# Reciprocal square root of the layer norm: first refinement moved from the Pool engine to the Vector engine, with the schedules of Pool, Vector and Scalar shifted to match

A Trainium2 kernel in raw Bass, reviewed for correctness before it was run.

## The reference

~~~python
import numpy as np
import jax
import jax.numpy as jnp
def _softmax(x, axis=-1):
    return jax.nn.softmax(x, axis=axis)
def _gelu(x):
    return jax.nn.gelu(x, approximate=True)
def _silu(x):
    return jax.nn.silu(x)
def _sigmoid(x):
    return jax.nn.sigmoid(x)
def _layernorm(x, axis=-1, eps=1e-05):
    m = jnp.mean(x, axis=axis, keepdims=True)
    v = jnp.var(x, axis=axis, keepdims=True)
    return (x - m) / jnp.sqrt(v + eps)
def _scatter_add(tgt, idx, src, axis=0):
    return tgt.at[idx].add(src)
def _segment_sum(src, seg, n):
    return jax.ops.segment_sum(src, seg, n)
kernel_name = 'mk_gnn_resnorm_d1_gnn_r32_82b123'
def setup_inputs(seed: int=0):
    np.random.seed(seed)
    _w = jnp.asarray
    def _rec_inputs():
        import jax
        import jax.numpy as jnp
        _gk = jax.random.key(seed)
        x = -1.686e-05 + 1 * jax.random.normal(jax.random.fold_in(_gk, 1), (50000, 160), jnp.float32)
        src = jax.random.randint(jax.random.fold_in(_gk, 2), (50000,), 0, 50000, jnp.int32)
        dst = jnp.minimum((50000 * jax.random.uniform(jax.random.fold_in(_gk, 3), (50000,)) ** 2.0).astype(jnp.int32), 49999)
        _o = jnp.argsort(dst, stable=True)
        src = src[_o]
        dst = dst[_o]
        edge_attr_4 = -0.000107899 + 1.00008 * jax.random.normal(jax.random.fold_in(_gk, 12), (50000, 4), jnp.float32)
        edge_attr_8 = 0.000398945 + 1.00003 * jax.random.normal(jax.random.fold_in(_gk, 13), (50000, 8), jnp.float32)
        node_vec1 = jax.random.uniform(jax.random.fold_in(_gk, 14), (50000, 1), jnp.float32, 0.0, 1)
        return (x, src, dst, edge_attr_4, edge_attr_8, node_vec1)
    x, src, dst, edge_attr_4, edge_attr_8, node_vec1 = _rec_inputs()
    def _L0_gnn_setup():
        import jax, jax.numpy as jnp
        import numpy as np
        INV3 = 1.0 / np.sqrt(3.0)
        def _fctp(x_s, x_v, attr, w0, w1):
            s = x_s @ w0 * (1.0 / np.sqrt(x_s.shape[-1])) * attr
            v = jnp.einsum('nud,uw->nwd', x_v, w1) * (1.0 / np.sqrt(x_v.shape[-2])) * attr[..., None]
            return (s, v)
        key = jax.random.key(seed)
        ks = jax.random.split(key, 16)
        N, E = (50000, 25000)
        inp = {'node_input': jax.random.normal(ks[0], (N, 160), jnp.float32), 'node_attr': jnp.ones((N, 1), jnp.float32), 'edge_attr': jax.random.normal(ks[1], (E, 4), jnp.float32), 'edge_scalars': jax.random.normal(ks[2], (E, 8), jnp.float32), 'sc_w0': jax.random.normal(ks[3], (64, 64), jnp.float32), 'sc_w1': jax.random.normal(ks[4], (32, 32), jnp.float32), 'lin1_w0': jax.random.normal(ks[5], (64, 64), jnp.float32), 'lin1_w1': jax.random.normal(ks[6], (32, 32), jnp.float32), 'fc_w1': jax.random.normal(ks[7], (8, 64), jnp.float32), 'fc_w2': jax.random.normal(ks[8], (64, 192), jnp.float32), 'lin2_w0': jax.random.normal(ks[9], (96, 64), jnp.float32), 'lin2_w1': jax.random.normal(ks[10], (96, 32), jnp.float32), 'lin3_w': jax.random.normal(ks[11], (96, 1), jnp.float32), 'edge_src': jax.random.randint(ks[12], (E,), 0, N), 'edge_dst': jax.random.randint(ks[13], (E,), 0, N), 'num_neighbors': 16}
        return inp
    _L0_gnn_all = _L0_gnn_setup()
    _L0_gnn_in = {k: v for k, v in _L0_gnn_all.items() if k in ('sc_w0', 'sc_w1', 'lin1_w0', 'lin1_w1', 'fc_w1', 'fc_w2', 'lin2_w0', 'lin2_w1', 'lin3_w')}
    del _L0_gnn_all
    return {'x': x, 'src': src, 'dst': dst, 'edge_attr_4': edge_attr_4, 'edge_attr_8': edge_attr_8, 'node_vec1': node_vec1, 'L0_gnn_sc_w0': _L0_gnn_in['sc_w0'], 'L0_gnn_sc_w1': _L0_gnn_in['sc_w1'], 'L0_gnn_lin1_w0': _L0_gnn_in['lin1_w0'], 'L0_gnn_lin1_w1': _L0_gnn_in['lin1_w1'], 'L0_gnn_fc_w1': _L0_gnn_in['fc_w1'], 'L0_gnn_fc_w2': _L0_gnn_in['fc_w2'], 'L0_gnn_lin2_w0': _L0_gnn_in['lin2_w0'], 'L0_gnn_lin2_w1': _L0_gnn_in['lin2_w1'], 'L0_gnn_lin3_w': _L0_gnn_in['lin3_w']}
def reference(x, src, dst, edge_attr_4, edge_attr_8, node_vec1, L0_gnn_sc_w0, L0_gnn_sc_w1, L0_gnn_lin1_w0, L0_gnn_lin1_w1, L0_gnn_fc_w1, L0_gnn_fc_w2, L0_gnn_lin2_w0, L0_gnn_lin2_w1, L0_gnn_lin3_w):
    import jax
    import jax.numpy as jnp
    def _L0_gnn_ref(node_input, node_attr, edge_attr, edge_scalars, sc_w0, sc_w1, lin1_w0, lin1_w1, fc_w1, fc_w2, lin2_w0, lin2_w1, lin3_w, edge_src, edge_dst, num_neighbors):
        import jax, jax.numpy as jnp
        import numpy as np
        INV3 = 1.0 / np.sqrt(3.0)
        def _fctp(x_s, x_v, attr, w0, w1):
            s = x_s @ w0 * (1.0 / np.sqrt(x_s.shape[-1])) * attr
            v = jnp.einsum('nud,uw->nwd', x_v, w1) * (1.0 / np.sqrt(x_v.shape[-2])) * attr[..., None]
            return (s, v)
        N = node_input.shape[0]
        h = jax.nn.silu(edge_scalars @ fc_w1 * (1.0 / np.sqrt(8.0)))
        weight = h @ fc_w2 * (1.0 / np.sqrt(64.0))
        xs, xv = (node_input[:, :64], node_input[:, 64:].reshape(N, 32, 3))
        sc_s, sc_v = _fctp(xs, xv, node_attr, sc_w0, sc_w1)
        f_s, f_v = _fctp(xs, xv, node_attr, lin1_w0, lin1_w1)
        gs = f_s[edge_src]
        gv = f_v[edge_src]
        ys, yv = (edge_attr[:, :1], edge_attr[:, 1:])
        w1_, w2_ = (weight[:, :64], weight[:, 64:128])
        w3_, w4_ = (weight[:, 128:160], weight[:, 160:192])
        m0a = gs * ys * w1_
        m0b = jnp.sum(gv * yv[:, None, :], -1) * INV3 * w4_
        m1a = gs[..., None] * yv[:, None, :] * w2_[..., None]
        m1b = gv * ys[..., None] * w3_[..., None]
        E = m0a.shape[0]
        edge_feat = jnp.concatenate([m0a, m0b, m1a.reshape(E, 192), m1b.reshape(E, 96)], -1)
        mid = jax.ops.segment_sum(edge_feat, edge_dst, num_segments=N)
        mid = mid / np.sqrt(float(num_neighbors))
        mid_s, mid_v = (mid[:, :96], mid[:, 96:].reshape(N, 96, 3))
        c_s, c_v = _fctp(mid_s, mid_v, node_attr, lin2_w0, lin2_w1)
        conv = jnp.concatenate([c_s, c_v.reshape(N, -1)], -1)
        scfeat = jnp.concatenate([sc_s, sc_v.reshape(N, -1)], -1)
        angle = 0.1 * (mid_s @ lin3_w) * (1.0 / np.sqrt(96.0)) * node_attr
        return jnp.cos(angle) * scfeat + jnp.sin(angle) * conv
    x = _layernorm(x + _L0_gnn_ref(x, node_vec1, edge_attr_4, edge_attr_8, L0_gnn_sc_w0, L0_gnn_sc_w1, L0_gnn_lin1_w0, L0_gnn_lin1_w1, L0_gnn_fc_w1, L0_gnn_fc_w2, L0_gnn_lin2_w0, L0_gnn_lin2_w1, L0_gnn_lin3_w, src, dst, 16), axis=-1)
    return x
_drawn_inputs = setup_inputs
def setup_inputs(seed=0):
    import zlib
    import numpy as np
    out = dict(_drawn_inputs(seed))
    spreads = {}
    factors = {'edge_attr_4': 8.0,
     'edge_attr_8': 8.0,
     'L0_gnn_lin1_w0': 8.0,
     'L0_gnn_lin1_w1': 8.0,
     'L0_gnn_fc_w1': 8.0,
     'L0_gnn_fc_w2': 8.0,
     'L0_gnn_lin2_w0': 8.0,
     'L0_gnn_lin2_w1': 8.0,
     'L0_gnn_lin3_w': 8.0}
    for name, (base, spread) in spreads.items():
        noise = np.random.default_rng([zlib.crc32(name.encode()), seed]).standard_normal(out[name].shape)
        drawn = base * np.exp(spread * noise) if base else spread * noise
        out[name] = jnp.asarray(drawn.astype(out[name].dtype))
    for name, factor in factors.items():
        out[name] = (out[name] * factor).astype(out[name].dtype)
    return out
~~~

## The kernel before

This version passed the check below.

Parts that the change does not touch are left out, as marked.

~~~python
import concourse.bass as bass
from concourse import mybir
from contextlib import ExitStack
import math
import numpy as np
P = 128
NS, NV, MU = 64, 96, 32
ROW = NS + NV
ROWA = ROW + 1
NW = 2 * NS + 2 * MU
EDGE_S = 8
OUTW = ROWA + MU
G = 4
SPARE = 8
RING = 48
X_RING = 48
GATHER_SEMS = 16
AHEAD = 60
TAIL = 8
SLOTS = 4
CHUNK = 4
ROUNDS = 2
ZEROING = 3
BATCH = 7
LOADED = 3
STAGED = 4
Y_RING = 18
EPS = 1e-5
NEIGHBORS = 16.0
CONSTANTS = {
    "ident": (P, P), "weight": (P, 2 * P), "fc_w1": (2 * EDGE_S, 2 * NS), "fc_w2": (P, NW), "lin1_a": (P, ROW),
    "lin1_b": (NS, 2 * NS), "lin2_a": (P, NS + 1 + MU), "lin2_b": (P, OUTW), "sc_a": (P, ROW), "sc_b": (P, 2 * NS),
}
def batches_of(groups, first, last):
    sizes = first + [BATCH] * ((groups - sum(first) - sum(last)) // BATCH) + last
    starts = [sum(sizes[:b]) for b in range(len(sizes))]
    return list(zip(starts, sizes))
def wait(eng, sem, count):
    if count > 0:
        eng.wait_ge(sem, count)
def gnn_program(nc, xa, x_odd, x_last, src, dst, dst_rows, ea4, ea8t, constants, acc, out):
    fp32, i32 = mybir.dt.float32, mybir.dt.int32
    ALU, ACT = mybir.AluOpType, mybir.ActivationFunctionType
    NT = dst.shape[1]
    NPAIR = NT // 2
    NG = NT // G
    NODES = NT * P
    BATCHES = batches_of(NG, [2, BATCH - 2], [])
    NB = len(BATCHES)
    LOAD_OF = [(b, i) for b, (_, count) in enumerate(BATCHES) for i in range(count)]
    STATS = batches_of(NG, [], [4, BATCH - 4])
    NK = len(STATS)
    STAT_OF = [(k, i) for k, (_, count) in enumerate(STATS) for i in range(count)]
    REFINE = 10
    TAIL_FIRST, TAIL_MIDDLE = STATS[NK - 3][0], STATS[NK - 2][0]
    def after(k):
        g, count = STATS[k]
        return g + count
    def batch_rows(t, b):
        g, count = BATCHES[b]
        return t[g * G * P:(g + count) * G * P, :].rearrange("(p j) c -> p j c", p=P)
    ZEROS = acc.shape[0] // (SPARE * P)
    acc_z = acc.rearrange("(c p k) r -> c p (k r)", p=P, k=SPARE)
    with ExitStack() as ctx:
        def sb(name, shape, dt=fp32):
            return ctx.enter_context(nc.sbuf_tensor(name, shape, dt))
        def ps(name):
            return ctx.enter_context(nc.psum_tensor(name, [P, 512], fp32))
        def sem(name):
            return ctx.enter_context(nc.semaphore(name))
        constants_sb = sb("constants_sb", [P, constants.shape[1]])
        views, column = [], 0
        for rows, columns in CONSTANTS.values():
            views.append(constants_sb[0:rows, column:column + columns])
            column += columns
        ident_sb, weight_sb, fc_w1_sb, fc_w2_sb, lin1_a_sb, lin1_b_sb, lin2_a_sb, lin2_b_sb, sc_a_sb, sc_b_sb = views
        half_pi = sb("half_pi", [P, 1])
        dst_f = sb("dst_f", [P, NT])
        spare_row = sb("spare_row", [P, NT], i32)
        to_spare = sb("to_spare", [P, NT])
        ea4_sb = sb("ea4_sb", [P, NT, 4])
        src_sb = sb("src_sb", [P, NT], i32)
        row_sb = sb("row_sb", [P, NT], i32)
        dst_i = row_sb
        is_last = sb("is_last", [P, NT])
        dstrow_sb = sb("dstrow_sb", [P, ROUNDS, 2 * CHUNK + 1, P], i32)
        CS_COLUMNS = LOADED * BATCH * G * ROWA
        shared = sb("shared", [P, CS_COLUMNS + Y_RING * G * ROW])
        cs_sb = shared[:, 0:CS_COLUMNS].rearrange("p (b j c) -> p b j c", b=LOADED, c=ROWA)
        y_sb = shared[:, CS_COLUMNS:CS_COLUMNS + Y_RING * G * ROW].rearrange("p (s j c) -> p s j c", s=Y_RING, c=ROW)
        at = 0
        def edge(columns):
            nonlocal at
            at += columns
            return shared[:, at - columns:at]
        comb_sb = edge(RING * 2 * ROWA).rearrange("p (s j c) -> p s j c", s=RING, j=2)
        feat_sb = edge(SLOTS * 2 * OUTW).rearrange("p (s j c) -> p s j c", s=SLOTS, j=2)
# ... lines 98 to 107 left out
        same_sb = edge(SLOTS * 2 * 2 * P).rearrange("p (s j e) -> p s j e", s=SLOTS, j=2)
        junk_sb = edge(2 * 2 * P).rearrange("p (j e) -> p j e", j=2)
        later_cnt = edge(2 * 2).rearrange("p (s j) -> p s j", s=2)
        shift_sb = edge(2 * 2).rearrange("p (s j) -> p s j", s=2)
        e8_sb = edge(ROUNDS * CHUNK * P)[0:2 * EDGE_S, :].rearrange("p (s k e) -> p s k e", s=ROUNDS, k=CHUNK)
        XN_COLUMNS = LOADED * BATCH * G * ROWA
        x_shared = sb("x_shared", [P, XN_COLUMNS + LOADED * BATCH * G * (ROW - P)])
        xn_sb = x_shared[:, 0:XN_COLUMNS].rearrange("p (b j c) -> p b j c", b=LOADED, c=ROWA)
        xl_sb = x_shared[:, XN_COLUMNS:].rearrange("p (b c) -> p b c", b=LOADED)
        x_sb = x_shared[:, 0:X_RING * 2 * ROWA].rearrange("p (s c) -> p s c", s=X_RING)
        xnt_zeros = sb("xnt_zeros", [P, max(SPARE * ROWA, 2 * (G + 1) * P)])
        xnt_sb = xnt_zeros[:, 0:2 * (G + 1) * P].rearrange("p (s c) -> p s c", s=2)
        zeros = xnt_zeros[:, 0:SPARE * ROWA]
        NJ = BATCH * G
        angles = sb("angles", [P, 3, NJ])
        turns = sb("turns", [P, BATCH, G + 1])
        reduced = sb("reduced", [P, BATCH, G + 1])
        red = sb("red", [P, 2, NJ])
        redabs = sb("redabs", [P, NJ])
        trig = sb("trig", [P, 2, 2, NJ])
        trig_a = sb("trig_a", [P, 2, 2, NJ])
        stats = sb("stats", [P, 2, NJ, 9])
        mdiff = sb("mdiff", [P, NJ])
        mdiff2 = sb("mdiff2", [P, BATCH, G + 1])
        msum = sb("msum", [P, BATCH, G + 1])
        var = sb("var", [P, 2, NJ])
        guess = sb("guess", [P, 2, NJ])
        fix = sb("fix", [P, NJ])
        fix2 = sb("fix2", [P, NJ])
        root = sb("root", [P, NJ])
        rstd_mean = sb("rstd_mean", [P, STAGED, 2, NJ])
        shift = sb("shift", [P, STAGED, NJ])
        XTZ, FPT, OC, W = (ctx.enter_context(nc.psum_tensor(n, [P, 2, 512], fp32)) for n in ("XTZ", "FPT", "OC", "W"))
        XT, Z, F, PT, OUT, COMB = XTZ[:, 0, :], XTZ[:, 1, :], FPT[:, 0, :], FPT[:, 1, :], OC[:, 0, :], OC[:, 1, :]
        xnt_banks = (XTZ, FPT)
        sc_banks = (W, OC)
        consts = sem("consts")
        idx_in = sem("idx_in")
        zeroed_tile = sem("zeroed_tile")
        acc_zeroed = [sem(f"acc_zeroed{s}") for s in range(ZEROING)]
        prep = sem("prep")
        weights_scaled = sem("weights_scaled")
        gathered = [sem(f"gathered{s}") for s in range(GATHER_SEMS)]
        src_in = sem("src_in")
        e8_in = [sem(f"e8_in{s}") for s in range(ROUNDS)]
        dstrow_in = [sem(f"dstrow_in{s}") for s in range(ROUNDS)]
        scattered = [sem(f"scattered{j}") for j in range(2)]
        xt_ready, z_ready, f_ready, w_ready = sem("xt_ready"), sem("z_ready"), sem("f_ready"), sem("w_ready")
        prodt_ready, out_ready, comb_ready = sem("prodt_ready"), sem("out_ready"), sem("comb_ready")
        h_done, xt_copied, f_copied, pt_copied = sem("h_done"), sem("xt_copied"), sem("f_copied"), sem("pt_copied")
        out_copied, comb_copied = sem("out_copied"), sem("comb_copied")
        q_done, prod_done, feat_done = sem("q_done"), sem("prod_done"), sem("feat_done")
        same_done, row_done = sem("same_done"), sem("row_done")
        tm_done, ts_done, vq_done, cnt_done, spare_done = (sem(n) for n in ("tm_done", "ts_done", "vq_done", "cnt_done", "spare_done"))
        last_done = sem("last_done")
# ... lines 163 to 169 left out
        times_sine, x_added, y_done, stats_done = sem("times_sine"), sem("x_added"), sem("y_done"), sem("stats_done")
        moments, guess_done, refined, mean_done, shift_done = (
            sem(n) for n in ("moments", "guess_done", "refined", "mean_done", "shift_done"))
        norm_done, norm_pool, norm_dve = sem("norm_done"), sem("norm_pool"), sem("norm_dve")
        chain = sem("chain")
        block = ctx.enter_context(nc.Block())
        @block.sync
        def _(sp):
# ... lines 178 to 220 left out
            for b in range(LOADED, NB):
                load_x(b)
                load_acc(b)
                g, count = BATCHES[b - 1]
                while stores < g - BATCH - 5:
                    store(stores)
                    stores += 1
# ... lines 228 to 233 left out
        def _(pool):
            pool.memset(zeros[:, :], 0.0).then_inc(zeroed_tile, 1)
            pool.memset(half_pi[:, :], math.pi / 2).then_inc(prep, 1)
            pool.iota(spare_row[:, :], pattern=[[0, NPAIR], [P, 2]], base=NODES, channel_multiplier=1).then_inc(prep, 1)
            def gather(n):
# ... lines 239 to 250 left out
            def scatter(t):
# ... lines 252 to 257 left out
                pool.indirect_dma_start(
                    out=acc, out_offset=bass.IndirectOffsetOnAxis(ap=row_sb[:, t:t + 1], axis=0),
                    in_=comb_sb[:, k % RING, j, :], in_offset=None, compute_op=ALU.add,
                ).then_inc(scattered[j], 16)
            pool.wait_ge(src_in, 16)
# ... lines 263 to 269 left out
                if t < over:
                    for n in range(t * left // over, (t + 1) * left // over):
                        gather(2 * AHEAD + n)
            def multiply_angle(b):
                g, count = BATCHES[b]
                n, slot = count * G, b % LOADED
                pool.wait_ge(acc_in[slot], (b // LOADED + 1) * 16)
                pool.wait_ge(xn_in[slot], (b // LOADED + 1) * 16)
                if b:
                    pool.wait_ge(red_done, b)
                pool.tensor_tensor(out=angles[:, 0, 0:n], in0=cs_sb[:, slot, 0:n, ROW], in1=xn_sb[:, slot, 0:n, 0],
                                   op=ALU.mult).then_inc(multiplied, 1)
            def scale_trig(b):
                n = BATCHES[b][1] * G
                pool.wait_ge(trig_done, b + 1)
                if b >= 2:
                    over, groups = BATCHES[b - 2]
                    pool.wait_ge(y_done, over + groups)
                    pool.wait_ge(times_sine, over + groups)
                attr = xn_sb[:, b % LOADED, 0:n, 0]
                for h in range(2):
                    last = pool.tensor_tensor(out=trig_a[:, b % 2, h, 0:n], in0=trig[:, b % 2, h, 0:n], in1=attr, op=ALU.mult)
                last.then_inc(triga_done, 1)
            def root_of(k):
                n, at = STATS[k][1] * G, k * REFINE
                v, w, t, u, y = var[:, k % 2, 0:n], guess[:, k % 2, 0:n], fix[:, 0:n], fix2[:, 0:n], root[:, 0:n]
                c = math.sqrt(ROW)
                pool.wait_ge(guess_done, k + 1)
                if k >= STAGED:
                    pool.wait_ge(norm_done, after(k - STAGED))
                    pool.wait_ge(shift_done, k - STAGED + 1)
                if k:
                    pool.wait_ge(refined, at)
                pool.tensor_tensor(out=t, in0=w, in1=w, op=ALU.mult).then_inc(refined, 1)
                yield
                pool.wait_ge(refined, at + 1)
                pool.tensor_tensor(out=t, in0=t, in1=v, op=ALU.mult).then_inc(refined, 1)
                yield
                pool.wait_ge(refined, at + 2)
                pool.tensor_scalar(u, t, 0.375, -1.25, ALU.mult, ALU.add).then_inc(refined, 1)
                yield
                pool.wait_ge(refined, at + 3)
                pool.tensor_tensor(out=t, in0=t, in1=u, op=ALU.mult).then_inc(refined, 1)
                yield
                pool.wait_ge(refined, at + 4)
                pool.tensor_scalar(u, t, 1.0, 1.875, ALU.mult, ALU.add).then_inc(refined, 1)
                yield
                pool.wait_ge(refined, at + 5)
                pool.tensor_tensor(out=y, in0=w, in1=u, op=ALU.mult).then_inc(refined, 1)
                yield
                pool.wait_ge(refined, at + 6)
                pool.tensor_tensor(out=t, in0=y, in1=y, op=ALU.mult).then_inc(refined, 1)
                yield
                pool.wait_ge(refined, at + 7)
                pool.tensor_tensor(out=t, in0=t, in1=v, op=ALU.mult).then_inc(refined, 1)
                yield
                pool.wait_ge(refined, at + 8)
                pool.tensor_scalar(u, t, -0.5 * c, 1.5 * c, ALU.mult, ALU.add).then_inc(refined, 1)
                yield
                pool.wait_ge(refined, at + 9)
                pool.tensor_tensor(out=rstd_mean[:, k % STAGED, 0, 0:n], in0=y, in1=u, op=ALU.mult).then_inc(refined, 1)
                yield
            def conv_times_sine(g):
                b, i = LOAD_OF[g]
                rows = slice(i * G, (i + 1) * G)
                if i == 0:
                    pool.wait_ge(triga_done, b + 1)
                cs = cs_sb[:, b % LOADED, rows, 0:ROW]
                sine = trig_a[:, b % 2, 1, rows].rearrange("p (g o) -> p g o", o=1).to_broadcast([P, G, ROW])
                pool.tensor_tensor(out=cs, in0=cs, in1=sine, op=ALU.mult).then_inc(times_sine, 1)
            def add_x(g):
                b, i = LOAD_OF[g]
                rows = slice(i * G, (i + 1) * G)
                cs = cs_sb[:, b % LOADED, rows, 0:ROW]
                pool.wait_ge(times_sine, g + 1)
                pool.tensor_tensor(out=cs, in0=cs, in1=xn_sb[:, b % LOADED, rows, 1:ROWA], op=ALU.add).then_inc(x_added, 1)
            def normalize_tail(g):
                k, i = STAT_OF[g]
                pool.wait_ge(shift_done, k + 1)
                n, y = i * G + 3, y_sb[:, g % Y_RING, 3, :]
                pool.tensor_scalar(y, y, rstd_mean[:, k % STAGED, 0, n:n + 1], shift[:, k % STAGED, n:n + 1],
                                   ALU.mult, ALU.add).then_inc(norm_pool, 1)
            for b in range(2):
                multiply_angle(b)
                scale_trig(b)
            conv_times_sine(0)
            behind = iter(())
            for g in range(NG):
                b, i = LOAD_OF[g]
                count = BATCHES[b][1]
                for k in range(NK - 1):
                    if g == after(k) + 2:
                        behind = root_of(k)
                if i == min(5, count - 1) and b >= 1 and b + 1 < NB:
                    scale_trig(b + 1)
                if g + 1 < NG:
                    conv_times_sine(g + 1)
                next(behind, None)
                next(behind, None)
                add_x(g)
                if i == 2 and b + 1 < NB:
                    multiply_angle(b + 1)
                next(behind, None)
                next(behind, None)
            for _ in behind:
                pass
            for g in range(TAIL_FIRST, TAIL_MIDDLE):
                normalize_tail(g)
            for _ in root_of(NK - 1):
                pass
        @block.tensor
        def _(pe):
            pe.wait_ge(consts, 16)
            pe.wait_ge(weights_scaled, 1)
            def combine(t):
                e, j = t // 2, t % 2
                if j == 0:
# ... lines 387 to 487 left out
        def _(act):
# ... lines 489 to 494 left out
            def load_rows(c):
                wait(act, same_done, (c - ROUNDS + 1) * CHUNK)
                rows = dst_rows[2 * c * CHUNK:2 * (c + 1) * CHUNK + 1, :].rearrange("(o j) e -> o j e", o=1)
                act.dma_start(dstrow_sb[:, c % ROUNDS, :, :], rows.to_broadcast([P, 2 * CHUNK + 1, P])
                              ).then_inc(dstrow_in[c % ROUNDS], 16)
            def copy_combined(t):
# ... lines 501 to 508 left out
            CHUNKS = NPAIR // CHUNK
# ... lines 510 to 512 left out
            for k in range(-1, NPAIR + 4):
# ... lines 514 to 534 left out
                if a < NPAIR:
                    act.wait_ge(z_ready, a + 1)
                    wait(act, w_ready, a - 1)
                    nc.scalar.activation(h_sb[:, a % 2, :], Z[:, 0:P], ACT.Silu, scale=1.0 / math.sqrt(8.0)
                                         ).then_inc(h_done, 1)
                    act.wait_ge(xt_ready, a + 1)
# ... lines 541 to 553 left out
                if b >= 2:
                    act.wait_ge(triga_done, b - 1)
                nc.scalar.activation(redabs[:, 0:n], red[:, b % 2, 0:n], ACT.Abs).then_inc(abs_done, 1)
                nc.scalar.activation(trig[:, b % 2, 1, 0:n], red[:, b % 2, 0:n], ACT.Sin)
                act.wait_ge(abs_done, b + 1)
                nc.scalar.activation(trig[:, b % 2, 0, 0:n], redabs[:, 0:n], ACT.Sin,
                                     bias=half_pi[:, :], scale=-1.0).then_inc(trig_done, 1)
            def normalize(s):
                k, i = STAT_OF[s]
                act.wait_ge(shift_done, k + 1)
                y = y_sb[:, s % Y_RING, :, :]
                for j in range(G if s < TAIL_FIRST else 2):
                    n = i * G + j
                    last = nc.scalar.activation(y[:, j, :], y[:, j, :], ACT.Identity, bias=shift[:, k % STAGED, n:n + 1],
                                                scale=rstd_mean[:, k % STAGED, 0, n:n + 1])
                last.then_inc(norm_done, 1)
            copy_transposed(0)
            for b in range(2):
                sines(b)
            normalized, ready = 0, 0
            for g in range(NG):
                b, i = LOAD_OF[g]
                if g + 1 < NG:
                    copy_transposed(g + 1)
                for k in range(NK):
                    if g == after(k) + 5:
                        ready = after(k)
                if normalized < ready:
                    normalize(normalized)
                    normalized += 1
                if i == 4 and b + 1 < NB:
                    sines(b + 1)
            while normalized < NG:
                normalize(normalized)
                normalized += 1
        @block.vector
        def _(dve):
            dve.wait_ge(consts, 16)
            s64, s32 = 1.0 / math.sqrt(NS), 1.0 / math.sqrt(MU)
            s96 = 1.0 / math.sqrt(NS + MU) / math.sqrt(NEIGHBORS)
            for w, s in ((fc_w2_sb, s64), (lin1_a_sb[0:NV, :], s32), (lin1_a_sb[NV:P, :], s64), (lin1_b_sb, s64), (sc_a_sb[0:NV, :], s32), (sc_a_sb[NV:P, :], s64), (sc_b_sb, s64),
                         (lin2_a_sb, s96), (lin2_b_sb, s96)):
                last = nc.vector.tensor_scalar(w[:, :], w[:, :], s, None, ALU.mult)
            last.then_inc(chain, 1)
            dve.wait_ge(chain, 1)
            nc.vector.tensor_scalar(lin2_a_sb[0:NS, NS:NS + 1], lin2_a_sb[0:NS, NS:NS + 1], 0.1, None, ALU.mult)
            nc.vector.tensor_scalar(lin2_b_sb[NV:P, :], lin2_b_sb[NV:P, :], 1.0 / math.sqrt(3.0), None,
                                    ALU.mult).then_inc(chain, 1)
            dve.wait_ge(chain, 2)
            nc.vector.tensor_scalar(lin2_b_sb[NV:P, ROW:ROWA], lin2_b_sb[NV:P, ROW:ROWA], 0.1, None,
                                    ALU.mult).then_inc(weights_scaled, 1)
# ... lines 605 to 610 left out
            for k in range(NPAIR + 3):
                d = k - 3
                if d >= 0:
                    o = feat_sb[:, d % SLOTS, :, :]
                    dve.wait_ge(out_copied, d + 1)
                    nc.vector.tensor_tensor(
                        vq_sb[:, :, :, :],
                        o[:, :, ROWA:OUTW].rearrange("p j (c o) -> p j c o", o=1).to_broadcast([P, 2, MU, 3]),
                        q_sb[:, d % SLOTS, :, 1:4].rearrange("p j (o c) -> p j o c", o=1).to_broadcast([P, 2, MU, 3]),
                        ALU.mult).then_inc(vq_done, 1)
                    chunk = d // CHUNK
# ... lines 622 to 631 left out
                    nc.vector.tensor_tensor(o[:, :, 0:NV], o[:, :, 0:NV],
                                            vq_sb[:, :, :, :].rearrange("p j c o -> p j (c o)"),
                                            ALU.add).then_inc(feat_done, 1)
                    dve.wait_ge(same_done, d + 1)
                    for j in range(2):
                        last = nc.vector.tensor_tensor_reduce(
                            out=junk_sb[:, j, :], in0=same_sb[:, d % SLOTS, j, :], in1=weight_sb[:, :], scale=1.0,
                            scalar=0.0, op0=ALU.mult, op1=ALU.add, accum_out=later_cnt[:, d % 2, j:j + 1])
                    last.then_inc(cnt_done, 1)
                if k < NPAIR:
                    dve.wait_ge(gathered[k % GATHER_SEMS], (k // GATHER_SEMS + 1) * 32)
                    nc.vector.tensor_tensor(q_sb[:, k % SLOTS, :, :], ea4_sb[:, 2 * k:2 * k + 2, :],
                                            x_sb[:, k % X_RING, 0:2 * ROWA:2 * ROWA - 1].rearrange(
                                                "p (j o) -> p j o", o=1).to_broadcast([P, 2, 4]),
                                            ALU.mult).then_inc(q_done, 1)
                if d >= 0:
# ... lines 648 to 653 left out
                if k < NPAIR:
# ... lines 655 to 658 left out
                    nc.vector.tensor_tensor(tm_sb[:, :, :, :], f[:, :, NS:ROW].rearrange("p j (d c) -> p j d c", d=3),
                                            q[:, :, 1:4].rearrange("p j (d o) -> p j d o", o=1).to_broadcast([P, 2, 3, MU]),
                                            ALU.mult).then_inc(tm_done, 1)
                if d >= 0:
                    dve.wait_ge(spare_done, d + 1)
                    nc.vector.tensor_tensor(row_sb[:, 2 * d:2 * d + 2], shift_sb[:, d % 2, :],
                                            dst_f[:, 2 * d:2 * d + 2], ALU.add).then_inc(row_done, 1)
                if k < NPAIR:
                    dve.wait_ge(w_ready, k + 1)
                    wait(dve, prodt_ready, k - 1)
                    for j in range(2):
                        nc.vector.scalar_tensor_tensor(pa_sb[:, k % 2, j, 0:NS], f[:, j, 0:NS], q[:, j, 0:1],
                                                       w[:, j, 0:NS], ALU.mult, ALU.mult)
                    dve.wait_ge(tm_done, k + 1)
                    nc.vector.tensor_reduce(ts_sb[:, :, :], tm_sb[:, :, :, :].rearrange("p j d c -> p j c d"),
                                            mybir.AxisListType.X, ALU.add).then_inc(ts_done, 1)
                    for j in range(2):
                        nc.vector.scalar_tensor_tensor(
                            pb_sb[:, k % 2, j, 0:NV].rearrange("p (d c) -> p d c", d=3),
                            f[:, j, NS:ROW].rearrange("p (d c) -> p d c", d=3), q[:, j, 0:1],
                            w[:, j, 2 * NS:2 * NS + MU].rearrange("p (o c) -> p o c", o=1).to_broadcast([P, 3, MU]),
                            ALU.mult, ALU.mult)
                    nc.vector.tensor_tensor(pa_sb[:, k % 2, :, NS:P], f[:, :, 0:NS], w[:, :, NS:2 * NS], ALU.mult)
                    dve.wait_ge(ts_done, k + 1)
                    nc.vector.tensor_tensor(pb_sb[:, k % 2, :, NV:P], ts_sb[:, :, :], w[:, :, 2 * NS + MU:NW],
                                            ALU.mult).then_inc(prod_done, 1)
            C1 = 6.28125
            C2 = 2.0 * math.pi - C1
            MAGIC = 1.5 * 2.0 ** 23
            PI = 3.1415925
            ANGLE_LINKS, MOMENT_LINKS = 4, 5
            X = mybir.AxisListType.X
            def by_group(t, count):
                return t[:, 0:count * G].rearrange("p (i j) -> p i j", j=G)
            def angle(b):
                count = BATCHES[b][1]
                n, at = count * G, b * ANGLE_LINKS
                tu, rd = turns[:, 0:count, 0:G], reduced[:, 0:count, 0:G]
                dve.wait_ge(multiplied, b + 1)
                nc.vector.tensor_scalar(tu, by_group(angles[:, 0, :], count), 1.0 / (2.0 * math.pi), MAGIC,
                                        ALU.mult, ALU.add).then_inc(angled, 1)
                yield
                dve.wait_ge(angled, at + 1)
                nc.vector.tensor_scalar(by_group(angles[:, 1, :], count), tu, -MAGIC, -C1, ALU.add, ALU.mult).then_inc(angled, 1)
                yield
                nc.vector.tensor_scalar(by_group(angles[:, 2, :], count), tu, -MAGIC, -C2, ALU.add, ALU.mult).then_inc(angled, 1)
                yield
                dve.wait_ge(angled, at + 3)
                nc.vector.tensor_reduce(rd, angles[:, :, 0:n].rearrange("p k (i j) -> p i j k", j=G), X, ALU.add
                                        ).then_inc(angled, 1)
                yield
                dve.wait_ge(angled, at + ANGLE_LINKS)
                if b >= 2:
                    dve.wait_ge(trig_done, b - 1)
                nc.vector.tensor_scalar(by_group(red[:, b % 2, :], count), rd, -PI, PI, ALU.max, ALU.min).then_inc(red_done, 1)
                yield
            def moments_of(k):
                count = STATS[k][1]
                n, at = count * G, k * MOMENT_LINKS
                st, md2, ms = stats[:, k % 2, 0:n, :], mdiff2[:, 0:count, 0:G], msum[:, 0:count, 0:G]
                dve.wait_ge(stats_done, after(k))
                nc.vector.tensor_reduce(mdiff[:, 0:n], st[:, :, 1:5:3], X, ALU.subtract).then_inc(moments, 1)
                yield
                nc.vector.tensor_reduce(ms, st[:, :, 1:5:3].rearrange("p (i j) k -> p i j k", j=G), X, ALU.add).then_inc(moments, 1)
                yield
                dve.wait_ge(moments, at + 1)
                nc.vector.tensor_reduce(md2, by_group(mdiff, count).rearrange("p i (j o) -> p i j o", o=1).to_broadcast([P, count, G, 2]),
                                        X, ALU.mult).then_inc(moments, 1)
                yield
                dve.wait_ge(moments, at + 3)
                nc.vector.tensor_scalar(st[:, :, 8].rearrange("p (i j) -> p i j", j=G), md2, ROW / 4.0, ROW * EPS,
                                        ALU.mult, ALU.add).then_inc(moments, 1)
                yield
                dve.wait_ge(moments, at + 4)
                if k >= 2:
                    dve.wait_ge(refined, (k - 1) * REFINE)
                nc.vector.tensor_reduce(var[:, k % 2, 0:n], st[:, :, 2:9:3], X, ALU.add).then_inc(moments, 1)
                yield
                dve.wait_ge(moments, at + 5)
                nc.vector.tensor_scalar(guess[:, k % 2, 0:n].bitcast(i32), var[:, k % 2, 0:n].bitcast(i32),
                                        -0.5, 1597463007.0, ALU.mult, ALU.add).then_inc(guess_done, 1)
                yield
                if k >= STAGED:
                    dve.wait_ge(shift_done, k - STAGED + 1)
                nc.vector.tensor_scalar(by_group(rstd_mean[:, k % STAGED, 1, :], count), ms, -0.5, None, ALU.mult).then_inc(mean_done, 1)
                yield
            def mean_shift(k):
                n = STATS[k][1] * G
                dve.wait_ge(refined, (k + 1) * REFINE)
                dve.wait_ge(mean_done, k + 1)
                if k >= STAGED:
                    dve.wait_ge(norm_done, after(k - STAGED))
                nc.vector.tensor_reduce(shift[:, k % STAGED, 0:n], rstd_mean[:, k % STAGED, :, 0:n].rearrange("p r n -> p n r"),
                                        X, ALU.mult).then_inc(shift_done, 1)
            def y_tile(g, j):
                b, i = LOAD_OF[g]
                n = i * G + j
                if j == 0:
                    dve.wait_ge(sc_ready, g + 1)
                    dve.wait_ge(x_added, g + 1)
                    if i == 0:
                        dve.wait_ge(triga_done, b + 1)
                    if g >= Y_RING:
                        dve.wait_ge(stored[g % Y_RING], g // Y_RING * 16)
                tile = nc.vector.scalar_tensor_tensor(
                    y_sb[:, g % Y_RING, j, :], sc_banks[g % 2][:, j // 2, j % 2 * ROW:(j % 2 + 1) * ROW],
                    trig_a[:, b % 2, 0, n:n + 1], cs_sb[:, b % LOADED, n, 0:ROW], ALU.mult, ALU.add)
                if j == G - 1:
                    tile.then_inc(y_done, 1)
# ... lines 768 to 774 left out
            def normalize_tail(g, tiles):
                k, i = STAT_OF[g]
                dve.wait_ge(shift_done, k + 1)
                for j in tiles:
                    n = i * G + j
                    y = y_sb[:, g % Y_RING, j, :]
                    last = nc.vector.tensor_scalar(y, y, rstd_mean[:, k % STAGED, 0, n:n + 1], shift[:, k % STAGED, n:n + 1],
                                                   ALU.mult, ALU.add)
                last.then_inc(norm_dve, 1)
            for b in range(2):
                for _ in angle(b):
                    pass
            ahead, behind = iter(()), iter(())
            for g in range(NG + 1):
                if g < NG:
                    b, i = LOAD_OF[g]
                    if i == 3 and b + 1 < NB:
                        ahead = angle(b + 1)
                for k in range(NK - 1):
                    if g == after(k) + 1:
                        behind = moments_of(k)
                for j in range(G):
                    if g < NG:
                        y_tile(g, j)
                    next(behind, None)
                for j in range(G):
                    if g:
                        stats_tile(g - 1, j)
                    next(behind, None)
                    next(ahead, None)
                for _ in ahead:
                    pass
                for k in range(NK - 2):
                    if g == after(k) + 4:
                        mean_shift(k)
            for _ in behind:
                pass
            for _ in moments_of(NK - 1):
                pass
            mean_shift(NK - 2)
            for g in range(TAIL_FIRST, TAIL_MIDDLE):
                normalize_tail(g, (2,))
            mean_shift(NK - 1)
            for g in range(TAIL_MIDDLE, NG):
                normalize_tail(g, (2, 3))
def layouts(x, src, dst, edge_attr_4, edge_attr_8, node_vec1, sc_w0, sc_w1, lin1_w0, lin1_w1, fc_w1,
            fc_w2, lin2_w0, lin2_w1, lin3_w, tiles):
    n, e = x.shape[0], src.shape[0]
    rows = tiles * P
    f32 = np.float32
    xa = np.zeros((rows, ROWA), f32)
    xa[:n, 0], xa[:n, 1:1 + NV], xa[:n, 1 + NV:] = node_vec1[:, 0], x[:, NS:], x[:, :NS]
    src_p = np.zeros(rows, np.int32)
    src_p[:e] = src
    dst_p = np.full(rows, n, np.int32)
    dst_p[:e] = dst
    ea4 = np.zeros((rows, 4), f32)
    ea4[:e] = edge_attr_4
    ea8 = np.zeros((rows, EDGE_S), f32)
    ea8[:e] = edge_attr_8
    def by_component(w, rows_grouped, cols_grouped):
# ... lines 836 to 843 left out
        if cols_grouped:
            m = m.transpose(0, 2, 1)
        return np.ascontiguousarray(m.reshape(3 * u, 3 * c))
    lin2_a = np.zeros((P, NS + 1 + MU), f32)
    lin2_a[:NS, :NS] = lin2_w0[:NS]
# ... lines 849 to 860 left out
    def two_tiles(w):
        m = np.zeros((2 * w.shape[0], 2 * w.shape[1]), f32)
        m[:w.shape[0], :w.shape[1]] = m[w.shape[0]:, w.shape[1]:] = w
        return m
    order = np.arange(P)
    values = {
# ... lines 867 to 878 left out
    constants = np.concatenate([np.pad(values[name], ((0, P - shape[0]), (0, 0)))
                                for name, shape in CONSTANTS.items()], axis=1)
    return {
        "xa": xa,
        "x_odd": np.concatenate([xa[:, 1 + P:], xa[:, 1:1 + P], xa[:, :1]], axis=1),
# ... lines 884 to 892 left out
def kernel(x, src, dst, edge_attr_4, edge_attr_8, node_vec1, L0_gnn_sc_w0, L0_gnn_sc_w1, L0_gnn_lin1_w0,
# ... lines 894 to 902 left out
    args = {k: nc.dram_tensor(k, a.shape, mybir.dt.from_np(a.dtype), kind="ExternalInput").ap()
            for k, a in arrays.items()}
    args["acc"] = nc.dram_tensor("acc", [(tiles + SPARE) * P, ROWA], mybir.dt.float32, kind="Internal").ap()
    args["out"] = nc.dram_tensor("out", [tiles * P, ROW], mybir.dt.float32, kind="ExternalOutput").ap()
    gnn_program(nc, **args)
    r = run_bass_kernel_spmd(nc, [arrays], core_ids=[0])
    got = r.results[0]["out"][:n]
    return np.concatenate([got[:, NV:], got[:, :NV]], axis=1)
~~~

## The change

The inverse standard deviation starts from a bit-trick guess and is refined by a cubic-order step and then a Newton step. This version moves the cubic step onto the Vector engine as six more links of `moments_of`, built from squaring reduces and completing the square, so that Pool keeps only the four-link Newton step. `REFINE` drops from 10 to 4 and `MOMENT_LINKS` rises from 5 to 11. The start points of `root_of`, `mean_shift` and the Scalar engine's `normalize` move later because the root now becomes available later.

~~~diff
--- before.py
+++ after.py
@@ -50,9 +50,9 @@
     LOAD_OF = [(b, i) for b, (_, count) in enumerate(BATCHES) for i in range(count)]
     STATS = batches_of(NG, [], [4, BATCH - 4])
     NK = len(STATS)
     STAT_OF = [(k, i) for k, (_, count) in enumerate(STATS) for i in range(count)]
-    REFINE = 10
+    REFINE = 4
     TAIL_FIRST, TAIL_MIDDLE = STATS[NK - 3][0], STATS[NK - 2][0]
     def after(k):
         g, count = STATS[k]
         return g + count
@@ -129,13 +129,14 @@
         stats = sb("stats", [P, 2, NJ, 9])
         mdiff = sb("mdiff", [P, NJ])
         mdiff2 = sb("mdiff2", [P, BATCH, G + 1])
         msum = sb("msum", [P, BATCH, G + 1])
-        var = sb("var", [P, 2, NJ])
-        guess = sb("guess", [P, 2, NJ])
+        newton = sb("newton", [P, 2, 4, NJ])
+        centred = sb("centred", [P, BATCH, G + 1])
+        factors = sb("factors", [P, 2, 2, BATCH, G + 1])
         fix = sb("fix", [P, NJ])
         fix2 = sb("fix2", [P, NJ])
-        root = sb("root", [P, NJ])
+        root = sb("root", [P, 2, NJ])
         rstd_mean = sb("rstd_mean", [P, STAGED, 2, NJ])
         shift = sb("shift", [P, STAGED, NJ])
         XTZ, FPT, OC, W = (ctx.enter_context(nc.psum_tensor(n, [P, 2, 512], fp32)) for n in ("XTZ", "FPT", "OC", "W"))
         XT, Z, F, PT, OUT, COMB = XTZ[:, 0, :], XTZ[:, 1, :], FPT[:, 0, :], FPT[:, 1, :], OC[:, 0, :], OC[:, 1, :]
@@ -291,43 +292,25 @@
                     last = pool.tensor_tensor(out=trig_a[:, b % 2, h, 0:n], in0=trig[:, b % 2, h, 0:n], in1=attr, op=ALU.mult)
                 last.then_inc(triga_done, 1)
             def root_of(k):
                 n, at = STATS[k][1] * G, k * REFINE
-                v, w, t, u, y = var[:, k % 2, 0:n], guess[:, k % 2, 0:n], fix[:, 0:n], fix2[:, 0:n], root[:, 0:n]
+                v, t, u, y = newton[:, k % 2, 0, 0:n], fix[:, 0:n], fix2[:, 0:n], root[:, k % 2, 0:n]
                 c = math.sqrt(ROW)
                 pool.wait_ge(guess_done, k + 1)
                 if k >= STAGED:
                     pool.wait_ge(norm_done, after(k - STAGED))
                     pool.wait_ge(shift_done, k - STAGED + 1)
                 if k:
                     pool.wait_ge(refined, at)
-                pool.tensor_tensor(out=t, in0=w, in1=w, op=ALU.mult).then_inc(refined, 1)
+                pool.tensor_tensor(out=t, in0=y, in1=y, op=ALU.mult).then_inc(refined, 1)
                 yield
                 pool.wait_ge(refined, at + 1)
                 pool.tensor_tensor(out=t, in0=t, in1=v, op=ALU.mult).then_inc(refined, 1)
                 yield
                 pool.wait_ge(refined, at + 2)
-                pool.tensor_scalar(u, t, 0.375, -1.25, ALU.mult, ALU.add).then_inc(refined, 1)
+                pool.tensor_scalar(u, t, -0.5 * c, 1.5 * c, ALU.mult, ALU.add).then_inc(refined, 1)
                 yield
                 pool.wait_ge(refined, at + 3)
-                pool.tensor_tensor(out=t, in0=t, in1=u, op=ALU.mult).then_inc(refined, 1)
-                yield
-                pool.wait_ge(refined, at + 4)
-                pool.tensor_scalar(u, t, 1.0, 1.875, ALU.mult, ALU.add).then_inc(refined, 1)
-                yield
-                pool.wait_ge(refined, at + 5)
-                pool.tensor_tensor(out=y, in0=w, in1=u, op=ALU.mult).then_inc(refined, 1)
-                yield
-                pool.wait_ge(refined, at + 6)
-                pool.tensor_tensor(out=t, in0=y, in1=y, op=ALU.mult).then_inc(refined, 1)
-                yield
-                pool.wait_ge(refined, at + 7)
-                pool.tensor_tensor(out=t, in0=t, in1=v, op=ALU.mult).then_inc(refined, 1)
-                yield
-                pool.wait_ge(refined, at + 8)
-                pool.tensor_scalar(u, t, -0.5 * c, 1.5 * c, ALU.mult, ALU.add).then_inc(refined, 1)
-                yield
-                pool.wait_ge(refined, at + 9)
                 pool.tensor_tensor(out=rstd_mean[:, k % STAGED, 0, 0:n], in0=y, in1=u, op=ALU.mult).then_inc(refined, 1)
                 yield
             def conv_times_sine(g):
                 b, i = LOAD_OF[g]
@@ -357,9 +340,9 @@
             for g in range(NG):
                 b, i = LOAD_OF[g]
                 count = BATCHES[b][1]
                 for k in range(NK - 1):
-                    if g == after(k) + 2:
+                    if g == after(k) + 4:
                         behind = root_of(k)
                 if i == min(5, count - 1) and b >= 1 and b + 1 < NB:
                     scale_trig(b + 1)
                 if g + 1 < NG:
@@ -575,9 +558,9 @@
                 b, i = LOAD_OF[g]
                 if g + 1 < NG:
                     copy_transposed(g + 1)
                 for k in range(NK):
-                    if g == after(k) + 5:
+                    if g == after(k) + 6:
                         ready = after(k)
                 if normalized < ready:
                     normalize(normalized)
                     normalized += 1
@@ -685,12 +668,14 @@
             C1 = 6.28125
             C2 = 2.0 * math.pi - C1
             MAGIC = 1.5 * 2.0 ** 23
             PI = 3.1415925
-            ANGLE_LINKS, MOMENT_LINKS = 4, 5
+            ANGLE_LINKS, MOMENT_LINKS = 4, 11
             X = mybir.AxisListType.X
             def by_group(t, count):
                 return t[:, 0:count * G].rearrange("p (i j) -> p i j", j=G)
+            def twice(t, count):
+                return t.rearrange("p i (j o) -> p i j o", o=1).to_broadcast([P, count, G, 2])
             def angle(b):
                 count = BATCHES[b][1]
                 n, at = count * G, b * ANGLE_LINKS
                 tu, rd = turns[:, 0:count, 0:G], reduced[:, 0:count, 0:G]
@@ -728,16 +713,41 @@
                 dve.wait_ge(moments, at + 3)
                 nc.vector.tensor_scalar(st[:, :, 8].rearrange("p (i j) -> p i j", j=G), md2, ROW / 4.0, ROW * EPS,
                                         ALU.mult, ALU.add).then_inc(moments, 1)
                 yield
+                v, h = newton[:, k % 2, 0, 0:n], newton[:, k % 2, 2, 0:n]
+                guess, factor = factors[:, k % 2, 0, 0:count, 0:G], factors[:, k % 2, 1, 0:count, 0:G]
+                off = centred[:, 0:count, 0:G]
+                s375 = math.sqrt(0.375)
                 dve.wait_ge(moments, at + 4)
                 if k >= 2:
                     dve.wait_ge(refined, (k - 1) * REFINE)
-                nc.vector.tensor_reduce(var[:, k % 2, 0:n], st[:, :, 2:9:3], X, ALU.add).then_inc(moments, 1)
+                nc.vector.tensor_reduce(v, st[:, :, 2:9:3], X, ALU.add).then_inc(moments, 1)
                 yield
                 dve.wait_ge(moments, at + 5)
-                nc.vector.tensor_scalar(guess[:, k % 2, 0:n].bitcast(i32), var[:, k % 2, 0:n].bitcast(i32),
-                                        -0.5, 1597463007.0, ALU.mult, ALU.add).then_inc(guess_done, 1)
+                nc.vector.tensor_scalar(guess.bitcast(i32), by_group(newton[:, k % 2, 0, :], count).bitcast(i32),
+                                        -0.5, 1597463007.0, ALU.mult, ALU.add).then_inc(moments, 1)
+                yield
+                dve.wait_ge(moments, at + 6)
+                nc.vector.tensor_reduce(by_group(newton[:, k % 2, 1, :], count), twice(guess, count), X, ALU.mult).then_inc(moments, 1)
+                yield
+                dve.wait_ge(moments, at + 7)
+                nc.vector.tensor_reduce(h, newton[:, k % 2, 0:2, 0:n].rearrange("p r n -> p n r"), X, ALU.mult).then_inc(moments, 1)
+                yield
+                dve.wait_ge(moments, at + 8)
+                nc.vector.tensor_scalar(off, by_group(newton[:, k % 2, 2, :], count), s375, -5.0 / 3.0 * s375,
+                                        ALU.mult, ALU.add).then_inc(moments, 1)
+                yield
+                dve.wait_ge(moments, at + 9)
+                nc.vector.tensor_reduce(by_group(newton[:, k % 2, 3, :], count), twice(off, count), X, ALU.mult).then_inc(moments, 1)
+                yield
+                dve.wait_ge(moments, at + 10)
+                nc.vector.tensor_scalar(factor, by_group(newton[:, k % 2, 3, :], count), 1.0, 5.0 / 6.0,
+                                        ALU.mult, ALU.add).then_inc(moments, 1)
+                yield
+                dve.wait_ge(moments, at + 11)
+                nc.vector.tensor_reduce(by_group(root[:, k % 2, :], count), factors[:, k % 2, :, 0:count, 0:G].rearrange("p r i j -> p i j r"),
+                                        X, ALU.mult).then_inc(guess_done, 1)
                 yield
                 if k >= STAGED:
                     dve.wait_ge(shift_done, k - STAGED + 1)
                 nc.vector.tensor_scalar(by_group(rstd_mean[:, k % STAGED, 1, :], count), ms, -0.5, None, ALU.mult).then_inc(mean_done, 1)
@@ -804,9 +814,9 @@
                     next(ahead, None)
                 for _ in ahead:
                     pass
                 for k in range(NK - 2):
-                    if g == after(k) + 4:
+                    if g == after(k) + 5:
                         mean_shift(k)
             for _ in behind:
                 pass
             for _ in moments_of(NK - 1):
~~~

## The check

The check is the build for the chip, then a run in the instruction-level simulator with its race detector on. The run must end, and the outputs must be finite and agree with the reference within bounds. The ways it can end:

A. it passes
B. a data race: two accesses to the same memory (SBUF, PSUM or DRAM) that nothing orders, a PSUM bank conflict among them
C. a semaphore race: a wait that different increments can meet, or an increment or clear that is not ordered with a wait and can change what the wait sees
D. deadlock or hang: instructions wait on each other for ever, whether the build finds the cycle, the simulator stops, or the run times out
E. NaN or inf turns up in an output or on the way
F. wrong values: finite, but they differ from the reference by more than the check allows
G. a read of memory that was never written or still holds another tile's data, or an access out of bounds
H. the build refuses the kernel: no space, an operand or instruction that the hardware rules do not allow, or a check of the builder such as low-precision accumulation
I. the chip stops the program with an error

## The review, before the run

Sizes: 50000 nodes need 391 tiles. Whole groups and batches of seven give NT = 392 and NG = 98. `STATS` is then thirteen sevens followed by 4 and 3, so NK = 15, with `after(12)` = 91, `after(13)` = 95 and `after(14)` = 98.

**Vector chain.**
- `moments` rises eleven times per trip (mdiff, ms, md2, st8, v, guess, square, h, off, square, factor), which matches `MOMENT_LINKS = 11`. Each new reader waits for its producer (`at + 5` to `at + 11`), and the root write increments `guess_done` once.
- The generator now has 13 yields against 8 `next(behind)` per group, so it spans groups `after(k)+1` and `after(k)+2`. For k = 13 that is groups 96 and 97, inside `range(NG + 1)`.

**Buffers.**
- `newton` and `root` are double buffered by `k % 2`. Their Vector rewrite follows `dve.wait_ge(refined, (k - 1) * REFINE)`, which covers Pool's last reads of trip k-2.
- `factors` and `centred` stay on the Vector engine. `fix` and `fix2` stay on Pool, behind `pool.wait_ge(refined, at)`.
- `rstd_mean` and `shift` keep their `norm_done` and `shift_done` guards.

**Numerics and shapes.**
- 0.375(h − 5/3)² + 5/6 = 0.375h² − 1.25h + 1.875, which is the old polynomial.
- The reduces have the same form as the existing `md2` and `mean_shift`.
- SBUF grows by about 1.3 KB per partition, to roughly 209 KB. The Trainium skill's SBUF page gives about 208 KiB (212,992 bytes) usable, so it is tight but should fit.

**Steady state.**
- Pool runs the four links of `root_of(k)` in group `after(k)+4`, after the root is ready in Vector group `after(k)+2`. `mean_shift(k)` follows at `after(k)+5` and `normalize` at `after(k)+6`.
- Group s is normalized in Scalar trip s+13, while `Y_RING` = 18 leaves five groups of slack. The visible store loop asks at most for a norm at Scalar trip g, with loads already issued through group g+13. No cycle appears there.

**Tail, the place that deserves the least trust.** Inside its group loop Pool starts roots only from this code:

`for g in range(NG):` … `for k in range(NK - 1): if g == after(k) + 4: behind = root_of(k)`

- For k = 12 the start is g = 95, which is reached.
- For k = 13 the start is 95 + 4 = 99, but the last g is 97. Wherever the batches cover all groups, `after(NK-2) + 4 = NG - 3 + 4 = NG + 1`, so the result does not then depend on the tile count.
- The old offset 2 gave exactly 97, and `for _ in behind: pass` drained the remainder. That drain now finds the exhausted `root_of(12)`.
- The code after the loop calls only `root_of(NK - 1)`. Therefore `root_of(13)` is never emitted.

Counting `refined`: trips 0 to 12 give 13 × 4 = 52.
- Pool finishes `normalize_tail` for groups 84 to 90, since `mean_shift(12)` runs in Vector group 96.
- Vector's `moments_of(14)` needs only `refined` ≥ 13 × 4 = 52, so it completes and `guess_done` reaches 15.
- Pool then enters `root_of(14)` and executes `pool.wait_ge(refined, at)` with at = 14 × 4 = 56. Only Pool increments `refined`, and its remaining increments lie behind this wait.
- Vector's `mean_shift(13)` also waits for `refined` ≥ 56.
- Scalar's `normalize(91)` waits for `shift_done` ≥ 14, and the final stores wait behind that.

Nothing can supply the missing four increments, so the program cannot end. The only other shifted starts tied to a group number are safe: Vector's `mean_shift` loop stops at k = 12 (group 96), with 13 and 14 called explicitly afterwards, and the Scalar engine has a final `while normalized < NG`. No earlier unordered access turned up that would be reported first.

Chances: A 2%, B 2%, C 1%, D 92%, E 0.5%, F 1%, G 0.5%, H 1%, I 0%.

Forecast: D.

## The result

The version deadlocked.

~~~text
DeadlockException: Deadlock detected!
simulate(): machine quiescent with 21 timeline(s) still parked — deadlock:
  core 0 I-18579: parked on SemWait { wait: SyncWait { sync_type: semaphore, id: 199, ant_name: Some("shift_done"), wait_mode: sem_ge_imm, wait_value: Some(14), wait_reg: None }, receive_overhead_ns: 8 }
  core 0 I-18580: parked on DeviceAcquire { device: Engine { engine: Activation, component: WAIT_STAGE }, role: OTHER, parts: DeviceParts { mask: 65535, mode: 0 } }
  core 0 I-18582: parked on DeviceAcquire { device: Engine { engine: Activation, component: WAIT_STAGE }, role: OTHER, parts: DeviceParts { mask: 65535, mode: 0 } }
  core 0 I-18583: parked on DeviceAcquire { device: Engine { engine: Activation, component: WAIT_STAGE }, role: OTHER, parts: DeviceParts { mask: 65535, mode: 0 } }
  core 0 I-18585: parked on DeviceAcquire { device: Engine { engine: Activation, component: WAIT_STAGE }, role: OTHER, parts: DeviceParts { mask: 65535, mode: 0 } }
  core 0 I-18586: parked on DeviceAcquire { device: Engine { engine: Activation, component: WAIT_STAGE }, role: OTHER, parts: DeviceParts { mask: 65535, mode: 0 } }
  core 0 I-18588: parked on DeviceAcquire { device: Engine { engine: Activation, component: WAIT_STAGE }, role: OTHER, parts: DeviceParts { mask: 65535, mode: 0 } }
  core 0 I-18589: parked on DeviceAcquire { device: Engine { engine: Activation, component: WAIT_STAGE }, role: OTHER, parts: DeviceParts { mask: 65535, mode: 0 } }
  core 0 I-18591: parked on DeviceAcquire { device: Engine { engine: Activation, component: WAIT_STAGE }, role: OTHER, parts: DeviceParts { mask: 65535, mode: 0 } }
  core 0 I-18597: parked on DeviceAcquire { device: Engine { engine: Activation, component: ISSUE_QUEUE }, role: OTHER, parts: DeviceParts { mask: 65535, mode: 0 } }
  core 0 I-26497: parked on SemWait { wait: SyncWait { sync_type: semaphore, id: 197, ant_name: Some("refined"), wait_mode: sem_ge_imm, wait_value: Some(56), wait_reg: None }, receive_overhead_ns: 11 }
  core 0 I-26539: parked on DeviceAcquire { device: Engine { engine: Pool, component: WAIT_STAGE }, role: OTHER, parts: DeviceParts { mask: 65535, mode: 0 } }
  core 0 I-26546: parked on SemWait { wait: SyncWait { sync_type: semaphore, id: 97, ant_name: Some("barrier_Pool_Activation_PE_DVE_SP_release"), wait_mode: sem_ge_imm, wait_value: Some(1), wait_reg: None }, receive_overhead_ns: 12 }
  core 0 I-422: parked on SemWait { wait: SyncWait { sync_type: semaphore, id: 202, ant_name: Some("norm_dv
~~~

## The repair

A later version passed the same check. Against the failing version:

~~~diff
--- before.py
+++ after.py
@@ -349,18 +349,20 @@
                     conv_times_sine(g + 1)
                 next(behind, None)
                 next(behind, None)
                 add_x(g)
                 if i == 2 and b + 1 < NB:
                     multiply_angle(b + 1)
                 next(behind, None)
                 next(behind, None)
             for _ in behind:
+                pass
+            for _ in root_of(NK - 2):
                 pass
             for g in range(TAIL_FIRST, TAIL_MIDDLE):
                 normalize_tail(g)
             for _ in root_of(NK - 1):
                 pass
         @block.tensor
         def _(pe):
             pe.wait_ge(consts, 16)
             pe.wait_ge(weights_scaled, 1)
~~~

## Why

**Who starts the roots.** NG = 98 and NK = 15, so `after(12)` = 91, `after(13)` = 95 and `after(14)` = 98. The last two entries of `STATS` have 4 and 3 groups, so, where the batches cover all groups as here, `after(NK - 2)` is NG − 3. On Pool, the line `for g in range(NG):` contains `if g == after(k) + 4:` and `behind = root_of(k)`.

For k = 12 that fires at g = 95, and the four `next(behind, None)` calls of that group emit all four links. For k = 13 it needs g = 99, and the last g is 97. The old offset of 2 gave exactly 97, and the drain `for _ in behind:` emitted the rest. After the change that drain finds `root_of(12)` already at its end, so the four instructions of `root_of(13)` are never in Pool's program.

**Counting `refined`.** Pool is its only source. Trips 0 to 12 give 13 × 4 = 52. `REFINE` was lowered to 4 correctly, and the counts are consistent; a whole trip is absent.

**Code order at the tail.**
- Pool: after the drain come `normalize_tail(g)` for groups 84 to 90, which need `shift_done` ≥ 13, and then `root_of(NK - 1)`. That call reaches `pool.wait_ge(refined, at)` with at = 14 × 4 = 56. Its own increments come after this wait.
- Vector: `moments_of(14)` needs `refined` ≥ 52 and can finish. Next is `mean_shift(NK - 2)`, which waits for `refined` ≥ 14 × 4 = 56. The raise of `shift_done` to 14 comes after it, and so do the Vector `normalize_tail` calls that raise `norm_dve`.
- Scalar: `normalize(91)` has k = 13 and waits for `shift_done` ≥ 14.

Vector and Pool therefore wait for increments that only the omitted trip would have made, and Scalar waits for Vector. It is not a cycle of instructions holding each other: the supplier does not exist.

**The message.** It lists `shift_done` with `wait_value: Some(14)`, followed by a queue of parked Activation instructions, which is Scalar at its first group with k = 13. It lists `refined` with `wait_value: Some(56)`. It breaks off inside a semaphore name, `norm_dv`, which among the names shown fits only `norm_dve`; in the code shown Vector raises that only behind `mean_shift(13)`.

**The repair.** `for _ in root_of(NK - 2):` with its `pass`, placed after the drain and before `normalize_tail` and `root_of(NK - 1)`, emits the missing trip. It waits for `refined` ≥ 52 and `guess_done` ≥ 14, both of which are reached, and brings `refined` to 56. `mean_shift(13)` and `root_of(14)` can then start, and the latter ends at 60.

This is a cure: it supplies real work, without which groups 91 to 94 would have no inverse deviation. No other line shown in the repair changes. The Vector chain, the new buffers and the other shifted offsets stay as they were in a version that passed, so they are not the cause.

**Not settled.** Two waits have the value 56, one on Pool and one on Vector. The printed line does not name its engine, and the list of 21 timelines is cut. The lines that wait on `norm_dve` are left out.

## On a chip

It would also hang a chip, because the engines' programs contain waits for `refined` ≥ 56 and only 52 increments ahead of them; this rests on the code. The Trainium skill's page "Debugging Trainium Hangs" names unsatisfiable semaphore waits among the causes of kernel hangs, and a run that outlives the timeout ends in an error; no chip run is shown.

## The review in hindsight

The review was right. The deciding step was to put the shifted start `after(k) + 4` against the loop's bound for the last k it serves: `after(NK-2) + 4 = NG - 3 + 4 = NG + 1`. It then checked that the drain and the one explicit call did not cover k = 13, and counted 52 increments against waits for 56. The tool's values of 56 and 14 agree.

One detail is incomplete. The review put the final stores behind Scalar's `shift_done` wait. The log shows a timeline parked on `norm_dve`, which hangs behind Vector's `mean_shift(13)` directly: Vector's `normalize_tail` for groups 84 to 90 comes after that call. The root is the same, and the store lines are left out.

## What to carry to other kernels

When a software pipeline's start offset is moved, put the last index it serves into the trigger and compare it with the loop's last trip. A trigger written as an equality inside a finite loop skips the trip without a sound when its value lies beyond the end, and a drain of the current generator does not recover one that was never started. Check every engine's epilogue for the indices that the loop no longer reaches, and count total increments against the largest wait.
